# A change to a kernel

A Trainium2 kernel in raw Bass. Each change is traced through the code before it is run; then its result is given, and at the end why.

## The inputs

The reference program's inputs, by name, type and shape:

~~~text
x: float32 [2048, 512]
adj: float32 [2048, 2048]
L1_gnn_W: float32 [8, 512, 64]
L1_gnn_a1: float32 [8, 64]
L1_gnn_a2: float32 [8, 64]
L1_gnn_W1: float32 [256, 512]
L1_gnn_b1: float32 [256]
L1_gnn_W2: float32 [128, 256]
L1_gnn_b2: float32 [128]
L1_gnn_W3: float32 [256, 128]
L1_gnn_b3: float32 [256]
L1_gnn_W4: float32 [512, 256]
L1_gnn_b4: float32 [512]
~~~

## The kernel

This version passes the check below. Parts that the changes do not touch are left out, as marked.

~~~python
from contextlib import ExitStack, nullcontext
import concourse.bass as bass
from concourse import mybir
F32 = mybir.dt.float32
F32R = mybir.dt.float32r
U8 = mybir.dt.uint8
ALU = mybir.AluOpType
ACT = mybir.ActivationFunctionType
AX_X = mybir.AxisListType.X
P = 128
N = 2048
F = 512
T = N // P
H = 8
# ... lines 15 to 17 left out
G8 = 8
# ... lines 19 to 30 left out
def refine_rsqrt(v, chain, count, d, root, y, tmp):
    v.reciprocal(y, root).then_inc(chain, 1)
    v.wait_ge(chain, count + 1)
    v.tensor_tensor(tmp, y, y, ALU.mult).then_inc(chain, 1)
    v.wait_ge(chain, count + 2)
    v.tensor_tensor(tmp, tmp, d, ALU.mult).then_inc(chain, 1)
    v.wait_ge(chain, count + 3)
    v.tensor_scalar(tmp, tmp, -0.5, 1.5, ALU.mult, ALU.add).then_inc(chain, 1)
    v.wait_ge(chain, count + 4)
    v.tensor_tensor(y, y, tmp, ALU.mult).then_inc(chain, 1)
# ... lines 41 to 49 left out
def load_half_rows(sp, rows, rows_loaded, adj_t, half, i, slot):
    sp.dma_start(rows[:, slot, :], adj_t[bass.ds(i * P, P), half * GW:(half + 1) * GW]
# ... lines 52 to 59 left out
def smooth_features(nc, ctx, sems, places, ring, bank, ident, G, rows, rows_loaded, x, adj, adj_t):
# ... lines 61 to 73 left out
    mv = sb("l0_mv", [P, T, 2])
    var = sb("l0_var", [P, T])
    root = sb("l0_root", [P, T])
    rstd = sb("l0_rstd", [P, T])
    nmr = sb("l0_nmr", [P, T])
    tmp = sb("l0_tmp", [P, T])
# ... lines 80 to 94 left out
    ln_chain = sem("l0_ln_chain")
# ... lines 96 to 164 left out
    def vector(v, ahead):
# ... lines 166 to 168 left out
        def statistics(c):
            lo, hi = CHUNKS[c]
            v.wait_ge(x_loaded[c], 16)
            for t in range(lo, hi):
                v.bn_stats(stats[:, t - lo, :], h[:, t, :]).then_inc(ln_chain, 1)
                link("stats", t)
        def variances(c):
            lo, hi = CHUNKS[c]
            for k in range(hi - lo):
                v.wait_ge(ln_chain, links["stats", lo + k])
                v.bn_aggr(mv[:, lo + k, :], stats[:, k, :]).then_inc(ln_chain, 1)
                link("mv", lo + k)
            v.wait_ge(ln_chain, links["mv", hi - 1])
            v.tensor_scalar(var[:, lo:hi], mv[:, lo:hi, 1], EPS, None, ALU.add).then_inc(var_ready, 1)
        def refine(c, n):
            part_of = slice(*CHUNKS[c])
            d, at, yy, to = var[:, part_of], root[:, part_of], rstd[:, part_of], tmp[:, part_of]
            if n == 0:
                v.wait_ge(ln_root, c + 1)
                v.reciprocal(yy, at).then_inc(ln_chain, 1)
                link("refined", c, 0)
                return
            v.wait_ge(ln_chain, links["refined", c, n - 1])
            if n == 1:
                v.tensor_tensor(to, yy, yy, ALU.mult).then_inc(ln_chain, 1)
            elif n == 2:
                v.tensor_tensor(to, to, d, ALU.mult).then_inc(ln_chain, 1)
            elif n == 3:
                v.tensor_scalar(to, to, -0.5, 1.5, ALU.mult, ALU.add).then_inc(ln_chain, 1)
            elif n == 4:
                v.tensor_tensor(yy, yy, to, ALU.mult).then_inc(ln_chain, 1)
            else:
                v.scalar_tensor_tensor(out=nmr[:, part_of], in0=mv[:, part_of, 0], scalar=-1.0,
# ... lines 202 to 204 left out
        def cut_lo(s):
            v.wait_ge(hi_ready, s + 1)
            v.tensor_tensor(s_lo[:, s % 2, :], step_source(s), s_hi[:, s % 2, :].bitcast(F32),
                            ALU.subtract).then_inc(lo_ready, 1)
        def cut_x_lo(s):
            i, count, hi, lo = x_of(s)
            v.wait_ge(x_hi_ready, count + 1)
            v.scalar_tensor_tensor(out=lo, in0=h[:, i, :], scalar=dinv[:, i, :], in1=hi.bitcast(F32),
                                   op0=ALU.mult, op1=ALU.subtract).then_inc(x_ready, 1)
        def add_now(i):
# ... lines 215 to 220 left out
            v.scalar_tensor_tensor(out=now[:, slot, :], in0=rows[:, slot, :], scalar=1.0,
                                   in1=now[:, slot, :], op0=ALU.mult, op1=ALU.add,
                                   accum_out=part[:, i, 0:1]).then_inc(summed, 1)
        def add_kept(i):
            if i == 0:
                v.wait_ge(sums_loaded[0], 32)
            v.scalar_tensor_tensor(out=kept_half(i), in0=rows_k[:, i % SLOTS, :], scalar=1.0,
                                   in1=kept_half(i), op0=ALU.mult, op1=ALU.add,
                                   accum_out=part[:, i, 1:2]).then_inc(summed, 1)
        def degree(i):
            v.wait_ge(summed, 2 * i + 2)
            v.tensor_scalar(deg[:, i, :], part[:, i, 0:1], part[:, i, 1:2], 2.0, ALU.add,
                            ALU.add).then_inc(deg_ready, 1)
# ... lines 234 to 237 left out
        def invert(i):
            v.wait_ge(root_ready, i + 1)
            v.reciprocal(y[:, i, :], droot[:, i, :]).then_inc(inv_chain, 1)
# ... lines 241 to 244 left out
        def correct(i):
            v.wait_ge(inv_chain, INV * i + 2)
            v.tensor_scalar(ytmp[:, i, :], ytmp[:, i, :], -0.25, 1.5, ALU.mult,
                            ALU.add).then_inc(inv_chain, 1)
# ... lines 249 to 365 left out
        for k in range(G8):
# ... lines 367 to 369 left out
            v.scalar_tensor_tensor(out=G[:, n, :], in0=bank[k][:], scalar=hdinv[:, n, :],
                                   in1=G[:, n, :], op0=ALU.mult, op1=ALU.add).then_inc(g_done, 1)
        v.wait_ge(part_kept, G8)
        for s in range(FIRST_LATE + 1, STEPS):
# ... lines 374 to 376 left out
            if k < G8:
# ... lines 378 to 382 left out
                v.scalar_tensor_tensor(out=G[:, k, :], in0=G[:, k, :], scalar=hdinv[:, k, :],
                                       in1=base[:, k % 2, :], op0=ALU.mult, op1=ALU.add
# ... lines 385 to 387 left out
        for k in range(G8):
            wait_for_sum(v, STEPS - 1, k)
            v.scalar_tensor_tensor(out=G[:, k, :], in0=bank[k][:], scalar=hdinv[:, k, :],
                                   in1=G[:, k, :], op0=ALU.mult, op1=ALU.add).then_inc(g_done, 1)
    def scalar(a):
        def take_ln_root(c):
            part_of = slice(*CHUNKS[c])
            a.wait_ge(var_ready, c + 1)
            a.activation(root[:, part_of], var[:, part_of], ACT.Sqrt).then_inc(ln_root, 1)
        def normalise(c, lo, hi):
            a.wait_ge(norm_ready, c + 1)
            for t in range(lo, hi):
                a.activation(h[:, t, :], h[:, t, :], ACT.Relu, bias=nmr[:, t:t + 1],
                             scale=rstd[:, t:t + 1]).then_inc(h_ready, 1)
# ... lines 402 to 417 left out
        normalise(0, 0, 1)
        a.wait_ge(summed, 1)
        cut_hi(0)
        normalise(0, 1, 2)
        take_root(0)
        normalise(0, 2, 3)
        cut_x_hi(0)
        normalise(0, 3, 4)
# ... lines 426 to 437 left out
        normalise(1, 4, 6)
        cut_hi(7)
        take_root(6)
        normalise(1, 6, 8)
# ... lines 442 to 450 left out
        normalise(2, 8, 10)
# ... lines 452 to 454 left out
        normalise(2, 10, 12)
        for i in range(9, T):
# ... lines 457 to 459 left out
            if i < 13:
                normalise(3, i + 3, i + 4)
# ... lines 462 to 464 left out
    def gpsimd(p):
        p.memset(ident[:], 0.0).then_inc(ident_made, 1)
        p.wait_ge(ident_made, 1)
        p.affine_select(out=ident[:], in_=ident[:], compare_op=ALU.not_equal, fill=1.0, base=0,
# ... lines 469 to 517 left out
def in_turns(count, *stages):
    for k in range(count + max(lag for _, lag in stages)):
        yield k
        for work, lag in stages:
            if 0 <= k - lag < count:
                work(k - lag, (k - lag) % 2)
def spread_and_project(nc, sems, first, ring, bank, G, rows, rows_loaded, mask, wh, e, fac, args, ident, x, adj_t, w,
# ... lines 525 to 528 left out
    with ExitStack() as ctx:
# ... lines 530 to 539 left out
        mv = sb("l1_mv", [P, T, 2], side="right")
        var = sb("l1_var", [P, T], side="right")
        root = sb("l1_root", [P, T], side="right")
        tmp = sb("l1_tmp", [P, T], side="right")
        rstd = sb("l1_rstd", [P, T], side="right")
        nmr = sb("l1_nmr", [P, T], side="right")
# ... lines 546 to 558 left out
        ln_chain = sem("l1_ln_chain")
# ... lines 560 to 562 left out
        dst_top = sb("l2_dst_top", [P, 1, H], side="right")
        tile_top = sb("l2_tile_top", [P, H], side="right")
        top = sb("l2_top", [H, 1], side="right")
        ones = sb("l2_ones", [H, P], side="right")
        top_on_diagonal = sb("l2_top_on_diagonal", [H, H], side="right")
# ... lines 568 to 584 left out
        top_ready = sem("l2_top_ready")
# ... lines 586 to 591 left out
        args_ready = sem("l2_args_ready")
# ... lines 593 to 597 left out
        s_n, d_m = e[:, :, 0:H], e[:, :, H:2 * H]
# ... lines 599 to 602 left out
        def sync(sp, spread_scores, keep_wh, e_late):
# ... lines 604 to 610 left out
            for n, a in enumerate((a1, a2)):
                row = a.rearrange("h d -> (h d)").rearrange("(o f) -> o f", o=1)
                sp.dma_start(a_b[:, n, :], row.to_broadcast([P, F])).then_inc(w_loaded, 16)
            def load_turn(g, j, shift):
                for r in range(SLOTS):
                    sp.wait_ge(lo_ready, T * g + SLOTS * j + r + 1 - SLOTS)
                    sp.wait_ge(mask_done, T * g + SLOTS * j + r + 1 - SLOTS)
                    load_half_rows(sp, rows, rows_loaded, adj_t, g, SLOTS * j + r + shift, r)
            for g in range(2):
                for j in range(1 - g, HALF_TURNS):
                    load_turn(g, j, G8)
                with sp.Fori(HALF_TURNS, T // SLOTS) as j:
                    load_turn(g, j, -G8)
            sp.wait_ge(x1_done, T)
            sp.dma_start(x1_store.rearrange("(t p) f -> p t f", p=P), x1[:]).then_inc(x1_stored, 16)
            def store_e(q):
                sp.wait_ge(e_copied, q + 1)
                sp.dma_start(e_rows[:, q * 512:(q + 1) * 512], turned_e(q, e_late)).then_inc(stored if q >= 2 else first_stored, 16)
            store_e(0)
            sp.wait_ge(first_stored, 16)
            spread_scores(0)
            keep_wh(0)
            keep_wh(1)
            keep_wh(2)
            store_e(1)
            sp.wait_ge(first_stored, 32)
            spread_scores(1)
            keep_wh(3)
            store_e(2)
            store_e(3)
            sp.wait_ge(stored, 32)
            sp.wait_ge(x1_stored, 16)
        def scalar(a, between):
            first_scalar(a)
            def cut_first():
                for r in range(SLOTS):
                    a.wait_ge(rows_loaded[r], 16 * (T // SLOTS) + 16)
                    if r < 2:
                        a.wait_ge(first_slot_free, 2 * T + r + 1)
                    a.wait_ge(slot_free, r + 1)
                    a.activation(a_hi[:, r % 2, :], rows[:, r, :], ACT.Copy).then_inc(hi_ready, 1)
            def cut_hi(g, turns):
                with a.Fori(*turns) as j:
                    for r in range(SLOTS):
                        a.wait_ge(rows_loaded[r], 16 * (T // SLOTS * (1 + g) + j) + 16)
                        a.wait_ge(slot_free, T * g + SLOTS * j + r + 1 - g)
                        if g and r == 1:
                            a.wait_ge(acc_done, G8)
                        a.activation(a_hi[:, r % 2, :], rows[:, r, :], ACT.Copy).then_inc(hi_ready, 1)
            def roots(g):
                half = slice(G8 * g, G8 * (g + 1))
                a.wait_ge(var_ready, g + 1)
                a.activation(root[:, half], var[:, half], ACT.Sqrt).then_inc(ln_root, 1)
            cut_first()
            cut_hi(0, (1, T // SLOTS))
            a.wait_ge(slot_free, T + 1)
            cut_hi(1, (0, 3))
            roots(0)
            cut_hi(1, (3, T // SLOTS))
            def cut_turned(t, b):
                a.wait_ge(turned, t + 3)
                a.wait_ge(wh_summed, t + 1)
                if t == 1:
                    a.wait_ge(acc_done, 2 * G8)
                a.activation(g_hi[:, b, :], bank[b][:], ACT.Copy).then_inc(t_hi_ready, 1)
            def normalise(t, b):
                a.wait_ge(turned, t + 1)
                a.activation(h2[:, b, :], x1[:, t, :], ACT.Relu, bias=nmr[:, t:t + 1],
                             scale=rstd[:, t:t + 1]).then_inc(h_ready, 1)
            def take_wh(t, b):
                a.wait_ge(wh_summed, t + 3)
                a.activation(wh[:, t, :, 0:HD], per_head(bank[2 + b][:]), ACT.Copy).then_inc(wh_ready, 1)
            a.sem_inc(wh_ready, 2)
            a.wait_ge(norm_ready, 1)
            a.wait_ge(mask_done, 2 * T)
# ... lines 686 to 692 stand in the diff
                    a.activation(tmp[:, 0:G8], root[:, 0:G8], ACT.Exp, scale=0.0).then_inc(table_loaded, 1)
                if k == G8:
                    a.wait_ge(norm_ready, 2)
                    a.wait_ge(x1_done, T)
                between(k)
        def factors(a, n):
            tiles = GROUPS[n]
            a.wait_ge(args_ready, n + 1)
            a.activation(fac["A"][:, tiles, :], args[0][:, tiles, :], ACT.Exp).then_inc(fac_ready, 1)
            a.activation(fac["C"][:, tiles, :], args[0][:, tiles, :], ACT.Exp, scale=SLOPE).then_inc(fac_ready, 1)
        def last_wh(a):
            a.wait_ge(wh_summed, T + 2)
            a.activation(wh[:, T - 1, :, 0:HD], per_head(bank[2 + (T - 1) % 2][:]), ACT.Copy).then_inc(wh_ready, 1)
        def late_factors(a):
            a.wait_ge(args_ready, 5)
            a.activation(args[2][:], args[1][:], ACT.Relu, scale=SLOPE - 1.0).then_inc(args_ready, 1)
            a.wait_ge(args_ready, 6)
            a.activation(args[1][:], args[1][:], ACT.Relu, scale=1.0 - SLOPE).then_inc(args_ready, 1)
            a.activation(fac["B"][:], args[2][:], ACT.Exp, scale=-1.0).then_inc(fac_ready, 1)
            a.wait_ge(args_ready, 7)
            a.activation(fac["D"][:], args[1][:], ACT.Exp, scale=-1.0).then_inc(fac_ready, 1)
        def late_scores(a, q, e_late):
            a.wait_ge(e_turned, q + 1)
            a.wait_ge(e_copied, q)
            a.activation(turned_e(q, e_late), bank[4 + q % 2][0:2 * H, :], ACT.Copy).then_inc(e_copied, 1)
        def gpsimd(p, between):
            first_gpsimd(p)
            p.sem_inc(prod_ready, 1)
            def products(t, b):
                p.wait_ge(wh_ready, t + 3)
                p.wait_ge(e_ready, 2 * t + 2)
                for n in range(2 if t < OWN else 1):
                    p.tensor_tensor(per_head(prod[:, b, n, :]), wh[:, t, :, 0:HD], per_head(a_b[:, n, :]),
                                    ALU.mult).then_inc(prod_ready, 1)
            p.wait_ge(w_ready, 2)
            for t in range(T - 1):
                products(t, t % 2)
                between(t)
        def vector(v, choose_early):
            def tile(j, r):
                if isinstance(j, int):
                    return (SLOTS * j + r + G8) % T
                return SLOTS * j + r - G8
            def cut(g, j, r):
                early = g == 0 and isinstance(j, int) and j == 0 and r < 2
                i, s, b = tile(j, r), T * g + SLOTS * j + r, r % 2
                if early:
                    v.wait_ge(first_slot_free, 2 * T + r + 1)
                v.wait_ge(slot_free, s + 1 if g == 0 or (j, r) == (0, 0) else s)
                if g and (j, r) == (0, 1):
                    v.wait_ge(acc_done, G8)
                v.tensor_copy(g_hi[:, b, :], G[:, i, :]).then_inc(g_chain, 1)
                v.wait_ge(g_chain, s + 1)
                v.tensor_tensor(g_lo[:, b, :], G[:, i, :], g_hi[:, b, :].bitcast(F32),
                                ALU.subtract).then_inc(g_ready, 1)
                v.wait_ge(hi_ready, s + 1)
                v.tensor_tensor(a_lo[:, b, :], rows[:, r, :], a_hi[:, b, :].bitcast(F32),
                                ALU.subtract).then_inc(lo_ready, 1)
                if not early:
                    mark(g, j, r)
            def mark(g, j, r):
                i = tile(j, r)
                v.tensor_scalar(mask[:, i, g * GW:(g + 1) * GW], rows[:, r, :], 0.0, None,
                                ALU.is_gt).then_inc(mask_done, 1)
            def add_y(g, banks=range(G8)):
                for k in banks:
                    n = G8 * g + k
                    v.wait_ge(acc_done, n + 1)
                    v.tensor_tensor(x1[:, n, :], bank[k][:], x1[:, n, :], ALU.add).then_inc(x1_done, 1)
            def statistics(t):
                v.wait_ge(x1_done, t + 1)
                v.bn_stats(stats[:, t, :], x1[:, t, :]).then_inc(stats_done, 1)
            def variances(g):
                half = slice(G8 * g, G8 * (g + 1))
                for t in range(G8 * g, G8 * (g + 1)):
                    v.wait_ge(stats_done, t + 1)
                    v.bn_aggr(mv[:, t, :], stats[:, t, :]).then_inc(mv_done, 1)
                v.wait_ge(mv_done, G8 * (g + 1))
# ... lines 771 to 792 stand in the diff
                v.wait_ge(ln_root, g + 1)
                refine_rsqrt(v, ln_chain, 5 * g, var[:, half], root[:, half], rstd[:, half], tmp[:, half])
                v.scalar_tensor_tensor(out=nmr[:, half], in0=mv[:, half, 0], scalar=-1.0,
                                       in1=rstd[:, half], op0=ALU.mult, op1=ALU.mult
                                       ).then_inc(norm_ready, 1)
            def ahead():
                v.wait_ge(first_g_done, G8)
                cut(0, 0, 0)
            first_vector(v, ahead)
            cut(0, 0, 1)
            mark(0, 0, 0)
            mark(0, 0, 1)
            v.memset(wh[:, :, :, HD:HE], 1.0)
            def mix(j):
                n, k = j // KC, j % KC
                if j == 0:
                    v.wait_ge(w_loaded, 16 * (KC + 2))
                if j < 2 * KC:
                    v.tensor_tensor(wh[:, j, :, 0:HD], w_f[:, k, :, :], per_head(a_b[:, n, :]), ALU.mult
                                    ).then_inc(w_chain, 1)
                if j:
                    n, k = (j - 1) // KC, (j - 1) % KC
                    v.wait_ge(w_chain, 2 * j - 1 if j > 1 else 1)
                    v.tensor_reduce(wa[:, k, n * H:(n + 1) * H], wh[:, j - 1, :, 0:HD], AX_X, ALU.add
                                    ).then_inc(w_chain, 1)
            for s in range(2, G8):
                cut(0, s // SLOTS, s % SLOTS)
                mix(s - 2)
            v.wait_ge(first_g_done, 2 * G8)
            with v.Fori(HALF_TURNS, T // SLOTS) as j:
                for r in range(SLOTS):
                    cut(0, j, r)
            cut(1, 0, 0)
            v.wait_ge(x_loaded, 16)
            add_y(0)
            for s in range(1, 2 * SLOTS):
                cut(1, s // SLOTS, s % SLOTS)
                if s <= G8 // 2:
                    statistics(2 * s - 2)
                    statistics(2 * s - 1)
                else:
                    mix(s + 1)
            variances(0)
            w_rows = w_f[:].rearrange("p k h d -> p k (h d)")
            v.tensor_copy(w_hi[:], w_rows).then_inc(w_chain, 1)
            for r in range(SLOTS):
                cut(1, 2, r)
                if r == 0:
                    v.wait_ge(w_chain, 4 * KC + 1)
                    v.tensor_tensor(w_lo[:], w_rows, w_hi[:].bitcast(F32), ALU.subtract).then_inc(w_ready, 1)
                    v.tensor_copy(wa_hi[:], wa[:]).then_inc(w_chain, 1)
                if r == 1:
                    v.wait_ge(w_chain, 4 * KC + 2)
                    v.tensor_tensor(wa_lo[:], wa[:], wa_hi[:].bitcast(F32), ALU.subtract).then_inc(w_ready, 1)
            norms(0)
            for r in range(SLOTS):
                cut(1, 3, r)
            add_y(1, range(0, 5))
            def cut_turned(t, b):
                v.wait_ge(t_hi_ready, t + 1)
                v.tensor_tensor(g_lo[:, b, :], bank[b][:], g_hi[:, b, :].bitcast(F32),
                                ALU.subtract).then_inc(t_lo_ready, 1)
            def reduce_part(t, b, n):
                v.tensor_reduce(e[:, t, n * H:(n + 1) * H], per_head(prod[:, b, n, :]),
                                AX_X, ALU.add).then_inc(e_ready, 1)
            def reduce_e(t, b):
                if t < OWN:
                    for n in range(2):
                        v.wait_ge(prod_ready, 2 * t + n + 2)
                        reduce_part(t, b, n)
                elif t == OWN:
                    v.wait_ge(wh_ready, t + 3)
                    v.wait_ge(e_ready, 2 * t + 2)
                    v.tensor_tensor(per_head(prod[:, b, 1, :]), wh[:, t, :, 0:HD], per_head(a_b[:, 1, :]),
                                    ALU.mult).then_inc(own_prod, 1)
                    v.wait_ge(own_prod, 1)
                    reduce_part(t, b, 1)
                else:
                    v.wait_ge(top_steps, 3)
                    v.tensor_copy(e[:, t, :], bank[7][:, 0:2 * H]).then_inc(e_ready, 2)
                    v.wait_ge(e_ready, 2 * t + 5)
            def take_e_t(q):
                v.wait_ge(e_turned, q + 1)
                v.tensor_copy(turned_e(q), bank[4 + q % 2][0:2 * H, :]).then_inc(e_copied, 1)
            v.sem_inc(e_ready, 4)
            v.wait_ge(ident_made, 2)
            v.memset(ones[:], 1.0).then_inc(top_ready, 1)
            def late_chain(t, b):
                if t == 4:
                    variances(1)
                if t == 5 or t == 6:
                    for n in range(3 * t - 15, 3 * t - 12):
                        late_norms(n)
# ... lines 886 to 900 stand in the diff
                    v.tensor_copy(dst_top[:, 0, :], bank[7][:, 2 * P:2 * P + H]).then_inc(top_ready, 1)
                    v.wait_ge(top_ready, 5)
                    exponents(0)
                if t == 10:
                    exponents(1)
                if t == 14:
                    exponents(2)
                if t in EARLY_Q:
                    choose_early(EARLY_Q[t])
            for k in in_turns(T, (cut_turned, 0), (late_chain, 0), (first_top, 0), (reduce_e, 2)):
                if k == 6:
                    v.wait_ge(e_ready, 2 * 4 + 4)
                    v.tensor_reduce(tile_top[:], d_m[:, GROUPS[0], :].rearrange("p t h -> p h t"), AX_X, ALU.max
                                    ).then_inc(top_ready, 1)
                if k == T:
                    choose_early(EARLY_Q[T])
                if k == 2:
                    add_y(1, range(5, G8))
                if 2 <= k < 5:
                    for t in ((0, 1, 2), (3, 4, 5), (6, 7))[k - 2]:
                        statistics(G8 + t)
                if k in (8, 13):
                    take_e_t((k - 8) // 5)
            exponents(3)
            v.wait_ge(prod_ready, 2 * OWN + 2)
            reduce_part(OWN, OWN % 2, 0)
        def late_args(v):
            v.wait_ge(e_ready, 2 * T + 4)
            v.scalar_tensor_tensor(out=args[1][:], in0=s_n, scalar=1.0, in1=dst_top[:].to_broadcast([P, T, H]),
                                   op0=ALU.mult, op1=ALU.add).then_inc(args_ready, 1)
        def check_range(v, safe):
            v.wait_ge(args_ready, 4)
            v.tensor_reduce(safe[:], args[0][:, 4:T, :].rearrange("p t h -> p (t h)"), AX_X, ALU.max).then_inc(chain, 1)
            v.wait_ge(chain, 1)
            v.tensor_scalar(safe[:], safe[:], CAP, None, ALU.is_le).then_inc(chain, 1)
            v.wait_ge(chain, 2)
        def tensor(pe):
            def turn(t, b):
                pe.wait_ge(h_ready, t + 1)
                for k in range(KC):
                    cols = slice(k * P, (k + 1) * P)
                    mm = pe.transpose(bank[b][:, cols], h2[:, b, cols], ident[:])
                mm.then_inc(turned, 1)
            pe.sem_inc(slot_free, 2)
            pe.sem_inc(turned, 2)
            pe.sem_inc(wh_summed, 2)
            first_tensor(pe)
            pe.wait_ge(ident_made, 2)
            def products(s, b, g, first, last, turns={}):
                pe.wait_ge(g_ready, s + 1)
                pe.wait_ge(lo_ready, s + 1)
                for k in range(G8):
                    if first and g == 0:
                        pe.wait_ge(first_g_done, G8 + k + 1)
                    if first and g == 1:
                        pe.wait_ge(x1_done, k + 1)
                    cols = slice(k * P, (k + 1) * P)
                    mm = split_product(pe, bank[k][:], a_hi[:, b, cols], a_lo[:, b, cols],
                                       g_hi[:, b, :], g_lo[:, b, :], first)
                    if last:
                        mm.then_inc(acc_done, 1)
                    if k in turns:
                        pe.wait_ge(x1_done, G8 + turns[k] + 1)
                        turn(turns[k], turns[k])
                if not last:
                    mm.then_inc(slot_free, 1)
            for g in range(2):
                products(T * g, 0, g, True, False)
                with pe.Fori(0, T // 2 - 1) as j:
                    products(T * g + 2 * j + 1, 1, g, False, False)
                    products(T * g + 2 * j + 2, 0, g, False, False)
                products(T * g + T - 1, 1, g, False, True, {4: 0, 6: 1} if g else {})
            def project(t, b):
                def early_steps(k):
# ... lines 975 to 980 stand in the diff
                        pe.matmul(bank[7][:, 2 * P:2 * P + H], ones[:], top_on_diagonal[:], start=True, stop=True
                                  ).then_inc(top_steps, 1)
                pe.wait_ge(t_hi_ready, t + 1)
                pe.wait_ge(wh_ready, t + 1)
                if t == T - 1:
                    pe.wait_ge(t_lo_ready, T)
                    sum_last_e(b)
                for k in range(KC):
                    x_k = g_hi[:, b, k * P:(k + 1) * P]
                    pe.matmul(bank[2 + b][:], x_k, w_hi[:, k, :], start=k == 0, stop=False, skip_group_check=True)
                    pe.matmul(bank[2 + b][:], x_k, w_lo[:, k, :], start=False, stop=False, skip_group_check=True)
                    early_steps(k)
                pe.wait_ge(t_lo_ready, t + 1)
                for k in range(KC):
                    mm = pe.matmul(bank[2 + b][:], g_lo[:, b, k * P:(k + 1) * P], w_hi[:, k, :], start=False,
                                   stop=k == KC - 1, skip_group_check=True)
                mm.then_inc(wh_summed, 1)
            def sum_last_e(b):
                pe.wait_ge(top_ready, 5)
                for k in range(KC):
                    cols = slice(k * P, (k + 1) * P)
                    mm = split_product(pe, bank[7][:, 0:2 * H], g_hi[:, b, cols], g_lo[:, b, cols],
                                       wa_hi[:, k, :], wa_lo[:, k, :], k == 0)
                mm.then_inc(top_steps, 1)
            pe.wait_ge(x1_done, G8 + 4)
            pe.wait_ge(w_ready, 2)
            def turn_e(tiles):
                for t in tiles:
                    q = t // 4
                    if t % 4 == 0 and q >= 2:
                        pe.wait_ge(e_copied, q - 1)
                    if t % 4 == 0:
                        pe.wait_ge(e_ready, 2 * (t + 4) + 4)
                    mm = pe.transpose(bank[4 + q % 2][0:2 * H, (t % 4) * P:(t % 4 + 1) * P], e[:, t, :], ident[:])
                    if t % 4 == 3:
                        mm.then_inc(e_turned, 1)
            def turn_more(t, b):
                if t > 1:
                    turn(t, b)
            for k in in_turns(T, (turn_more, 0), (project, 1)):
                if k == 7:
                    turn_e(range(0, 4))
                if k == 11:
                    turn_e(range(4, 8))
            turn_e(range(8, 12))
        def last_turns(pe):
            pe.wait_ge(e_copied, 2)
            for t in range(12, T):
                if t == 12 or t == OWN:
                    pe.wait_ge(e_ready, 2 * (OWN if t < OWN else T) + 4)
                mm = pe.transpose(bank[5][0:2 * H, (t % 4) * P:(t % 4 + 1) * P], e[:, t, :], ident[:])
            mm.then_inc(e_turned, 1)
        return ((sync, vector, scalar, gpsimd, tensor), (late_args, check_range, last_wh, factors, late_factors, late_scores, last_turns),
                (wh_summed, wh_ready, e_ready, e_copied), x1_stored, (first_stored, stored), fac_ready, len(EARLY_Q))
def attend_and_finish(nc, before, bank, wh, e, mask, ident, adj, e_rows, fac, wh_store, x1_store, weights, weight_parts, small, out):
    with ExitStack() as ctx:
        def sb(name, shape, dt=F32):
            return ctx.enter_context(nc.sbuf_tensor(name, shape, dt))
        def sem(name):
            return ctx.enter_context(nc.semaphore(name))
        GT = 4
        QW = GT * P
        QUAD = 4
        MR = 2 * QUAD
        PW = 4 * HE
        A_HI, A_LO, C_HI, C_LO = range(4)
        FIRST = ((0, 6), (1, 6), (2, 2), (3, 2))
        BOTH_C = slice(2 * HE, 6 * HE)
        def of_head(which, head):
            first, step = FIRST[which]
            start = (first + step * head) * HE
            return slice(start, start + HE) if isinstance(head, int) else bass.ds(start, HE)
        def of_sums(which, hh):
            start = of_head(which, hh).start - hh * PW
# ... lines 1055 to 1073 left out
        with ExitStack() as later:
            exact = attend_exactly(nc, ctx, later, bank, wh, e, ident, adj, e_rows, wh_store)
# ... lines 1076 to 1140 left out
        dense = Dense(nc, ctx, "l5", EARLY, bank, wh, ident, dense_buffers)
        again = Dense(nc, ctx, "l7", 0, bank, wh, ident, dense_buffers)
# ... lines 1143 to 1151 left out
        def combine(eng, r, tiles, hp):
# ... lines 1153 to 1157 left out
            def factor(f, hh):
                h = 2 * hp + hh
                return fac[f][:, tiles, h:h + 1].to_broadcast([P, GT, HE])
            def chosen(hh, n):
                a_hi, a_lo, c_hi, c_lo = (o_q[hh][:, :, of_sums(which, hh)] for which in (A_HI, A_LO, C_HI, C_LO))
                eng.wait_ge(q_bank_free, GT * (2 * r + hh + 2))
                eng.tensor_tensor(c_hi, c_hi, c_lo, ALU.add).then_inc(summed, 1)
                eng.tensor_tensor(a_hi, a_hi, a_lo, ALU.add).then_inc(summed, 1)
                follow(n + 2)
                eng.tensor_tensor(a_hi, a_hi, factor("B", hh), ALU.mult).then_inc(summed, 1)
            def finish(hh, n):
                a_hi, c_hi = (o_q[hh][:, :, of_sums(which, hh)] for which in (A_HI, C_HI))
                eng.tensor_tensor(m_hi[:, :, hh, :], m_hi[:, :, hh, :], c_hi,
                                  ALU.subtract).then_inc(summed, 1)
# ... lines 1172 to 1175 left out
                eng.tensor_tensor(wh[:, tiles, 2 * hp + hh, :], a_hi, m_hi[:, :, hh, :],
                                  ALU.add).then_inc(summed, 1)
            def first_head():
                chosen(0, 0)
                eng.wait_ge(m_bank_free, GT * (r + 2))
                eng.tensor_tensor(m_hi, m_hi, m_lo, ALU.add).then_inc(summed, 1)
# ... lines 1182 to 1192 left out
        with nc.Block() as block:
            @block.sync
            def _(sp):
                def load_src(r):
                    for hh in range(2):
# ... lines 1198 to 1200 left out
                        sp.dma_start(src[:, hh, :], row.to_broadcast([P, QW])).then_inc(src_loaded[hh], 16)
# ... lines 1202 to 1207 left out
                for r in range(2, LAST + 1):
                    load_src(r)
                    if r == LAST - 2:
# ... lines 1211 to 1217 left out
                        sp.dma_start(b4_s[:, 0, :], b4.rearrange("(o f) -> o f", o=1).to_broadcast([P, F])
# ... lines 1219 to 1241 left out
            def _(v):
# ... lines 1243 to 1318 left out
                v.tensor_reduce(fine_sum[:], fine[:].rearrange("p n o -> p (n o)"), AX_X, ALU.add
# ... lines 1320 to 1388 left out
            def _(a):
# ... lines 1390 to 1470 left out
                for k in range(2):
                    a.wait_ge(second_whole_ready, k + 1)
                    half = slice(k * G8, (k + 1) * G8)
                    a.activation(parts[0][:, half, of_head(C_HI, 1)], second_c[:, half, :], ACT.Copy
# ... lines 1475 to 1577 left out
            def _(p):
                def first_product(k):
                    tiles = slice(k * QUAD, (k + 1) * QUAD)
                    p.wait_ge(fac_ready, 2 * k + 1)
                    p.tensor_tensor(first_whole(0, k), wh[:, tiles, 0, :],
                                    fac["A"][:, tiles, 0:1].to_broadcast([P, QUAD, HE]),
                                    ALU.mult).then_inc(first_whole_ready, 1)
                def first_rest(k, n):
                    tiles = slice(k * QUAD, (k + 1) * QUAD)
                    p.wait_ge(first_hi, 2 * k + 2 - n)
                    p.tensor_tensor(parts[0][:, tiles, of_head((A_LO, C_LO)[n], 0)], first_whole(n, k),
                                    parts[0][:, tiles, of_head((A_HI, C_HI)[n], 0)].bitcast(F32),
                                    ALU.subtract).then_inc(first_lo, 1)
# ... lines 1591 to 1609 left out
                def second_rest(which, tiles):
                    p.tensor_tensor(parts[0][:, tiles, of_head((A_LO, C_LO)[which], 1)], (second_a, second_c)[which][:, tiles, :],
                                    parts[0][:, tiles, of_head((A_HI, C_HI)[which], 1)].bitcast(F32),
                                    ALU.subtract).then_inc(second_lo, 1)
# ... lines 1614 to 1622 left out
                for half in halves:
                    p.tensor_tensor(second_c[:, half, :], wh[:, half, 1, :],
                                    fac["C"][:, half, 1:2].to_broadcast([P, G8, HE]), ALU.mult).then_inc(second_whole_ready, 1)
                for k, half in enumerate(halves):
                    p.wait_ge(second_hi, k + 1)
                    second_rest(1, half)
                p.tensor_tensor(second_a, wh[:, :, 1, :], fac["A"][:, :, 1:2].to_broadcast([P, T, HE]),
# ... lines 1630 to 1634 left out
                for hp in range(H // 2):
                    def cut_and_combine(r, k, b, hp=hp):
                        more = hp + 1 < H // 2
                        first_head, second_head = combine(p, r, bass.ds(2 * GT * k + GT * b, GT), hp)
                        if more:
# ... lines 1640 to 1642 left out
                            p.tensor_tensor(whole[:], wh[:, :, head, :].rearrange("p t o e -> p t (o e)"),
                                            fac["AC"[b]][:, :, head].to_broadcast([P, T, HE]),
# ... lines 1645 to 1647 left out
                        if not more and r == LAST - 2:
                            p.wait_ge(w_hi_ready, 1)
                            p.tensor_tensor(w1_lo[:], w1_s[:], w1_hi[:].bitcast(F32), ALU.subtract
# ... lines 1651 to 1654 left out
                        if not more and r == LAST:
                            p.wait_ge(w_hi_ready, 4)
                            for dst, src_w, hi in ((w2_lo, w2_s, w2_hi), (w3_lo, w3_s, w3_hi), (w4_lo, w4_s, w4_hi)):
                                p.tensor_tensor(dst[:], src_w[:], hi[:].bitcast(F32), ALU.subtract
# ... lines 1659 to 1661 left out
                        if more:
# ... lines 1663 to 1665 left out
                            p.tensor_tensor(part[:, :, of_head((A_LO, C_LO)[b], k)], whole[:],
                                            part[:, :, of_head((A_HI, C_HI)[b], k)].bitcast(F32),
                                            ALU.subtract).then_inc(part_lo, 1)
# ... lines 1669 to 1846 left out
def attend_exactly(nc, ctx, tiles, bank, wh, e, ident, adj, e_rows, wh_store):
# ... lines 1848 to 1858 left out
    top = sb("l6_top", [P, 1])
# ... lines 1860 to 1874 left out
    def sync(sp):
        sp.dma_start(wh[:].rearrange("p t h e -> p t (h e)"),
                     wh_store.rearrange("(t p) f -> p t f", p=P)).then_inc(wh_loaded, 16)
        def load(t, unit, h):
# ... lines 1879 to 1881 left out
            sp.dma_start(dst[:], e_rows[H + h:H + h + 1, :].to_broadcast([P, N])).then_inc(dst_loaded, 16)
        units(sp, load)
    def vector(v):
        v.sem_inc(kept, 1)
        def score(t, unit, h):
            if h == 0:
# ... lines 1888 to 1890 left out
                v.tensor_scalar(shut[:], rows[:], -NEG, NEG, ALU.mult, ALU.add).then_inc(masked, 1)
                v.wait_ge(masked, 2 * t + 2)
            v.wait_ge(dst_loaded, 16 * unit + 16)
            v.tensor_scalar(z[:], dst[:], e[:, bass.ds(t, 1), h], None, ALU.add).then_inc(scored, 1)
# ... lines 1895 to 1900 left out
            v.tensor_tensor(z[:], z[:], shut[:], ALU.add).then_inc(scored, 1)
            v.wait_ge(scored, 6 * unit + 4)
            v.tensor_reduce(top[:], z[:], AX_X, ALU.max).then_inc(scored, 1)
            v.wait_ge(scored, 6 * unit + 5)
            v.tensor_scalar(z[:], z[:], top[:], None, ALU.subtract).then_inc(scored, 1)
# ... lines 1906 to 1920 left out
    def tensor(pe):
        pe.wait_ge(wh_loaded, 16)
        def average(t, unit, h):
            pe.wait_ge(exp_done, unit + 1)
            for k in range(4):
                for b in range(4):
                    m = 4 * k + b
                    mm = pe.transpose(bank[k][:, b * P:(b + 1) * P], probs[:, m * P:(m + 1) * P], ident[:])
# ... lines 1929 to 1936 left out
class Dense:
# ... lines 1938 to 1943 left out
    def __init__(self, nc, ctx, tag, early, bank, wh, ident, tiles):
        def sem(name):
            return ctx.enter_context(nc.semaphore(f"{tag}_{name}"))
        self.early, self.bank, self.wh, self.ident = early, bank, wh, ident
# ... lines 1948 to 2010 left out
    def whole_to(self, layer, c, m, acc):
        at = (layer, c, m)
        return self.whole[:, self.OTHERS.index(at), :] if at in self.OTHERS else acc
    def shares(self, v, c, count=1, fine=None, checked=None):
# ... lines 2015 to 2020 left out
        v.reciprocal(self.share[:, n, :], self.share[:, n, :]).then_inc(self.share_ready, 1)
        v.wait_ge(self.share_ready, turn + 2)
    def average_tile(self, v, i):
        j = i - self.GT * self.early
        z = self.wh[:, i, :, 0:HD]
        v.tensor_tensor(z, z, self.share[:, i * H:(i + 1) * H, :].to_broadcast([P, H, HD]), ALU.mult
# ... lines 2027 to 2031 left out
    def elu_tile(self, v, i):
# ... lines 2033 to 2035 left out
        v.scalar_tensor_tensor(out=self.packed[:, i, :].rearrange("p (h d) -> p h d", h=H),
                               in0=self.last_neg[:, j % 2, :, :], scalar=-1.0, in1=z, op0=ALU.add,
                               op1=ALU.max).then_inc(self.last_enc_ready, 1)
    def elu_chunk(self, v, c):
        tiles = range(self.GT * c, self.GT * (c + 1))
# ... lines 2041 to 2045 left out
    def take_lo(self, v, c, k):
        v.wait_ge(self.hi_ready, KC * c + k + 1)
        v.tensor_tensor(self.enc_t_lo[c % 2][:, k, :], self.bank[self.TURN_BANKS[k % 2]][:],
                        self.enc_t_hi[c % 2][:, k, :].bitcast(F32), ALU.subtract).then_inc(self.lo_ready, 1)
    def finish_row(self, v, c, t):
        v.wait_ge(self.pool_done, c + 1 if c < self.NCH - 1 else c + 1 + len(self.OTHERS))
        for n, cols in enumerate(self.columns(c, t)):
            v.wait_ge(self.rows_done, self.GT * c + t + 1 + n)
            v.tensor_tensor(self.res[c % 2][:, t, cols], self.row_bank(c, t, n)[:, cols], self.res[c % 2][:, t, cols],
                            ALU.add).then_inc(self.out_ready, 1)
    def add_bias(self, p, c):
        res = self.res[c % 2]
        p.wait_ge(self.x_loaded[c % 2], 16 * (c // 2) + 16)
        p.tensor_tensor(res[:], res[:], self.b4_s[:].to_broadcast([P, self.GT, F]), ALU.add).then_inc(self.pool_done, 1)
    def other_rests(self, p):
        p.wait_ge(self.o2_ready, 2 * 2 + 2)
        p.tensor_tensor(self.o2[1][:], self.whole[:, 0, :], self.o2[0][:].bitcast(F32), ALU.subtract
                        ).then_inc(self.pool_done, 1)
        p.wait_ge(self.o1_ready, 2 * self.K1 * 3 + 2)
        p.tensor_tensor(self.o1[1][:, 3 % 2, 0, :], self.whole[:, 1, :], self.o1[0][:, 3 % 2, 0, :].bitcast(F32),
                        ALU.subtract).then_inc(self.pool_done, 1)
# ... lines 2067 to 2069 left out
    def average_chunk(self, p, c):
        n = self.GT * H // 2
        p.wait_ge(self.share_ready, 2 * c + 2)
        for k, z in enumerate(self.halves(c)):
            share = self.share[:, (2 * c + k) * n:(2 * c + k + 1) * n, :]
            p.tensor_tensor(z, z, share.to_broadcast([P, n, HD]), ALU.mult).then_inc(self.averaged, 1)
    def elu_early(self, v, c, t):
# ... lines 2077 to 2079 left out
        v.scalar_tensor_tensor(out=self.packed[:, i, :].rearrange("p (h d) -> p h d", h=H), in0=neg, scalar=-1.0,
                               in1=self.wh[:, i, :, 0:HD], op0=ALU.add, op1=ALU.max).then_inc(self.enc_ready, 1)
# ... lines 2082 to 2116 left out
    def rest1(self, v, c, m):
        v.wait_ge(self.o1_ready, 2 * (self.K1 * c + m) + 2)
        v.tensor_tensor(self.o1[1][:, c % 2, m, :], self.bank[self.SUM1_BANKS[m]][:],
                        self.o1[0][:, c % 2, m, :].bitcast(F32), ALU.subtract).then_inc(self.rest_ready, 1)
    def rest2(self, v, c):
        v.wait_ge(self.o2_ready, 2 * c + 2)
        v.tensor_tensor(self.o2[1][:], self.bank[self.SUM2_BANKS[c]][:], self.o2[0][:].bitcast(F32),
                        ALU.subtract).then_inc(self.rest_ready, 1)
    def rest3(self, v, c, m):
        v.wait_ge(self.o3_ready, 2 * (self.K3 * c + m) + 2)
        v.tensor_tensor(self.o3[1][:, c % 2, m, :], self.bank[self.SUM3_BANKS[m]][:],
                        self.o3[0][:, c % 2, m, :].bitcast(F32), ALU.subtract).then_inc(self.rest_ready, 1)
    def turn(self, pe, c, k):
# ... lines 2130 to 2135 left out
        for t in range(self.GT):
            mm = pe.transpose(self.bank[self.TURN_BANKS[k % 2]][:, t * P:(t + 1) * P],
                              self.packed[:, self.GT * c + t, k * P:(k + 1) * P], self.ident[:])
# ... lines 2139 to 2195 left out
def build(nc, x, adj, adj_t, w, a1, a2, w1_t, b1, w2_t, b2, w3_t, b3, w4_t, b4, out):
# ... lines 2197 to 2200 left out
    with ExitStack() as ctx:
        def sb(name, shape, dt=F32, within=ctx):
            return within.enter_context(nc.sbuf_tensor(name, shape, dt))
        bank = [ctx.enter_context(nc.psum_tensor(f"bank{k}", [P, 512], F32)) for k in range(8)]
        ident = sb("ident", [P, P])
# ... lines 2206 to 2208 left out
        args = [sb(f"args{k}", [P, T, H]) for k in range(3)]
# ... lines 2210 to 2223 left out
        first = smooth_features(nc, smooth, ctx, places, ring, bank, ident, G, rows, rows_loaded, x, adj, adj_t)
# ... lines 2225 to 2233 left out
        before = spread_and_project(nc, ctx, first, ring, bank, G, rows, rows_loaded, mask, wh, e, fac, args, ident,
                                    x, adj_t, w, a1, a2, e_rows, x1_store)
        smooth.close()
        attend_and_finish(nc, before, bank, wh, e, mask, ident, adj, e_rows, fac, wh_store, x1_store,
# ... lines 2238 to 2256 left out
~~~

## The check

Each version is built for the chip and then run in the instruction-level simulator with its race detector on. The run must end, and the outputs must be finite and agree with the reference within bounds. A version can fail by a data race, a semaphore race, a deadlock, NaN or inf, wrong values, a read of memory that it has not written, or a refusal by the build. The simulator fills memory that was never written with NaN and refuses most reads of bytes that still belong to an earlier tile.

## Change 1, to the kernel above

~~~diff
--- before.py
+++ after.py
@@ -686,7 +686,12 @@
             def take_early_wh(t, b):
                 if t < T - 1:
                     take_wh(t, b)
-            for k in in_turns(T, (normalise, 0), (cut_turned, 1), (take_early_wh, 2)):
+            def cut_more(t, b):
+                if t < T - 1:
+                    cut_turned(t, b)
+            for k in in_turns(T, (normalise, 0), (cut_more, 1), (take_early_wh, 2)):
+                if k == T:
+                    cut_turned(T - 1, (T - 1) % 2)
                 if k == 6:
                     roots(1)
                 if k == 7:
@@ -771,22 +776,31 @@
                 v.tensor_scalar(var[:, half], mv[:, half, 1], EPS, None, ALU.add).then_inc(var_ready, 1)
             def late_norms(n):
                 half = slice(G8, T)
-                d, y, at = var[:, half], rstd[:, half], tmp[:, half]
+                d, y = var[:, half], rstd[:, half]
+                y_bank, at_bank = (bank[7][:, 3 * P + G8 * k:3 * P + G8 * (k + 1)] for k in range(2))
                 if n == 0:
                     v.wait_ge(ln_root, 2)
                     v.reciprocal(y, root[:, half]).then_inc(ln_chain, 1)
+                    v.reciprocal(y_bank, root[:, half]).then_inc(ln_chain, 1)
                     return
-                v.wait_ge(ln_chain, 5 + n)
+                v.wait_ge(ln_chain, 6 + n)
                 if n == 1:
-                    v.scalar_tensor_tensor(out=at, in0=y, scalar=-0.5, in1=y, op0=ALU.mult, op1=ALU.mult).then_inc(ln_chain, 1)
+                    v.scalar_tensor_tensor(out=at_bank, in0=y_bank, scalar=-0.5, in1=y, op0=ALU.mult, op1=ALU.mult
+                                           ).then_inc(ln_chain, 1)
                 elif n == 2:
-                    v.scalar_tensor_tensor(out=at, in0=at, scalar=1.0, in1=d, op0=ALU.mult, op1=ALU.mult).then_inc(ln_chain, 1)
+                    v.scalar_tensor_tensor(out=at_bank, in0=at_bank, scalar=1.0, in1=d, op0=ALU.mult, op1=ALU.mult
+                                           ).then_inc(ln_chain, 1)
                 elif n == 3:
-                    v.scalar_tensor_tensor(out=at, in0=at, scalar=1.0, in1=y, op0=ALU.mult, op1=ALU.mult).then_inc(ln_chain, 1)
+                    v.scalar_tensor_tensor(out=at_bank, in0=at_bank, scalar=1.0, in1=y, op0=ALU.mult, op1=ALU.mult
+                                           ).then_inc(ln_chain, 1)
                 elif n == 4:
-                    v.scalar_tensor_tensor(out=y, in0=y, scalar=1.5, in1=at, op0=ALU.mult, op1=ALU.add).then_inc(ln_chain, 1)
+                    v.scalar_tensor_tensor(out=y_bank, in0=y, scalar=1.5, in1=at_bank, op0=ALU.mult, op1=ALU.add
+                                           ).then_inc(ln_chain, 1)
+                    v.scalar_tensor_tensor(out=y, in0=y, scalar=1.5, in1=at_bank, op0=ALU.mult, op1=ALU.add
+                                           ).then_inc(ln_chain, 1)
                 else:
-                    v.scalar_tensor_tensor(out=nmr[:, half], in0=mv[:, half, 0], scalar=-1.0, in1=y,
+                    v.wait_ge(ln_chain, 12)
+                    v.scalar_tensor_tensor(out=nmr[:, half], in0=mv[:, half, 0], scalar=-1.0, in1=y_bank,
                                            op0=ALU.mult, op1=ALU.mult).then_inc(norm_ready, 1)
             def norms(g):
                 half = slice(G8 * g, G8 * (g + 1))
@@ -886,15 +900,16 @@
             def exponents(n):
                 tiles = GROUPS[n]
                 v.wait_ge(e_ready, 2 * 4 * (n + 1) + 4 if n < 3 else 2 * T + 3)
-                top_t = dst_top[:].to_broadcast([P, 4, H])
-                v.scalar_tensor_tensor(out=args[0][:, tiles, :], in0=d_m[:, tiles, :], scalar=1.0, in1=top_t,
-                                       op0=ALU.mult, op1=ALU.subtract).then_inc(args_ready, 1)
+                top_at = bank[7][:, 2 * P:2 * P + H].rearrange("p (o h) -> p o h", o=1) if n < 3 else dst_top[:]
+                v.scalar_tensor_tensor(out=args[0][:, tiles, :], in0=d_m[:, tiles, :], scalar=1.0,
+                                       in1=top_at.to_broadcast([P, 4, H]), op0=ALU.mult, op1=ALU.subtract
+                                       ).then_inc(args_ready, 1)
             def first_top(t, b):
                 if t == 7:
                     v.wait_ge(top_steps, 1)
                     v.tensor_reduce(top[:], bank[7][0:H, 0:P], AX_X, ALU.max).then_inc(top_ready, 1)
                     v.wait_ge(top_ready, 3)
-                    v.scalar_tensor_tensor(out=top_on_diagonal[:], in0=ident[0:H, 0:H], scalar=top[:], in1=ident[0:H, 0:H],
+                    v.scalar_tensor_tensor(out=top_on_diagonal[:], in0=bank[7][0:H, P:P + H], scalar=top[:], in1=ident[0:H, 0:H],
                                            op0=ALU.mult, op1=ALU.mult).then_inc(top_ready, 1)
                 if t == 8:
                     v.wait_ge(top_steps, 2)
@@ -975,6 +990,7 @@
                     if t == 6 and k == 1:
                         pe.wait_ge(x1_done, T)
                         pe.wait_ge(top_ready, 2)
+                        pe.transpose(bank[7][0:H, P:P + H], ident[0:H, 0:H], ident[0:H, 0:H])
                         pe.transpose(bank[7][0:H, 0:P], tile_top[:], ident[:]).then_inc(top_steps, 1)
                     if t == 7 and k == 3:
                         pe.wait_ge(top_ready, 4)
~~~

### Trace

1. Hunks in order.
 - Scalar loop: `cut_turned` for tile 15 moves from the lag-1 stage at k = 16 into the body of k = 16. It touches bank[1], g_hi slot 1 and `t_hi_ready`.
 - `late_norms`: `tmp` is replaced by `at_bank` (bank[7] columns 392 to 399) and a copy of y goes to `y_bank` (columns 384 to 391), on all 128 partitions. `ln_chain` counts move.
 - `exponents`: for n < 3, in1 becomes bank[7] columns 256 to 263.
 - `first_top` at t = 7: in0 becomes bank[7][0:8, 128:136].
 - TensorE `early_steps` at t = 6, k = 1: an added transpose of `ident[0:H, 0:H]` into that place.

2. Scalar move. `in_turns` yields k before its stages, so tile 15 is now cut at the start of the k = 16 body, ahead of `between(16)`. It waits `turned` ≥ 18 and `wh_summed` ≥ 16. `turned` starts at 2, so 18 means turn(15) is done. `wh_summed` starts at 2, so 16 means project(13) is done. TensorE issues project(13) at its k = 14 and turn(15) at k = 15. project(13) needs `wh_ready` ≥ 14, which take_wh(11) gives on Scalar at k = 13, already issued. `cut_more` skips tile 15, so the increments of `t_hi_ready` remain 16. What `between(16)` issues is left out. The printed waits form no cycle.

3. `ln_chain` counts. norms(0) leaves 5. n = 0 adds two: 6 (y) and 7 (y_bank). n = 1 waits 6 + 1 = 7, then 8; n = 2 waits 8, then 9; n = 3 waits 9, then 10; n = 4 waits 10 and adds 11 and 12; n = 5 waits 11 and then `v.wait_ge(ln_chain, 12)`. Every read-after-write on VectorE therefore has its semaphore. In n = 4 the second instruction overwrites y, which the first reads; that is a write after an earlier read with no wait between them, and the second op also reads y itself. `norm_ready` follows the wait for 12, so Scalar sees the final rstd.

4. Arithmetic. at = -0.5·y·y, then ·d, then ·y, then y·1.5 + at: the same Newton step as before. nmr = -mean·y_bank, and y_bank holds the refined y. Values hold.

5. Operand legality. Each `scalar_tensor_tensor` has one tensor in PSUM: n = 1 has y_bank and y, n = 2 has at_bank and d, n = 3 has at_bank and y, n = 4 has y and at_bank, n = 5 has mv and y_bank. The Trainium skill's page on PSUM says a second PSUM tensor input reads as zeros; none occurs here. Writes are fp32, so the 4-byte rule holds. `exponents` has `d_m` in SBUF and bank[7] in PSUM; `first_top` has bank[7] and `ident`, with `top` a pointer scalar.

6. Who writes the new reads? bank[7][0:8, 128:136] is written by the added transpose, issued before the transpose that increments `top_steps`. Matmuls complete in program order, so `top_steps` ≥ 1 covers both. Identity transposed is identity, so `top_on_diagonal` keeps its value. Columns 256 to 263 come from the t = 7 matmul, and the t = 8 branch waits `top_steps` ≥ 2 before exponents(0). The data are present.

7. Does `sum_last_e` collide with exponents(1) or (2), which now read bank[7] at t = 10 and 14? It is issued after `pe.wait_ge(t_lo_ready, T)`, met by VectorE's cut_turned(15) at k = 15, which sits after exponents(2) (k = 14) in VectorE's FIFO. exponents(3) reads `dst_top`. That pair is ordered.

8. Does `late_norms` share bank[7] in time with TensorE? The first uses are n = 0 to 2 at t = 5. Earlier TensorE work there is the g = 1 accumulation, which `add_y(1, range(5, G8))` at k = 2 reads after `acc_done`. The next TensorE work there is `early_steps` of project(6), gated by `pe.wait_ge(top_ready, 2)`. `top_ready` is 1 from the memset of `ones`; 2 comes from the `tile_top` reduction in the body of VectorE's k = 6, after late_chain(5). So n = 0 to 2 are ordered.

9. The second batch is n = 3, 4, 5 in late_chain(6). VectorE order at k = 6: body (`tile_top`, `top_ready` → 2), then cut_turned(6), then late_norms(3), (4), (5). Thus `top_ready` reaches 2 before these instructions. What else could hold TensorE back? project(6) needs:
 - `t_hi_ready` ≥ 7: Scalar's cut_turned(6), at Scalar k = 7, waits only turn(6) and project(4).
 - `wh_ready` ≥ 7: take_wh(4), which needs project(4).
 - `x1_done` ≥ 16: from k = 2.
 - project(5)'s `t_lo_ready` ≥ 6: VectorE k = 5.
 - turn_e(0 to 3): `e_ready` ≥ 12, reduce_e(3) at VectorE k = 5.
 - turn(7): `h_ready` ≥ 8. Scalar first waits for `norm_ready` ≥ 2 at k = 8, too late to gate this.
 The wait for `t_lo_ready` ≥ 7 stands after the k loop of project(6), so it follows the transposes. No wait on TensorE's path covers late_norms(3) to (5).

10. And the other direction: does VectorE wait for the transposes? late_norms(3) to (5) wait only on `ln_chain`; `top_steps` is first waited for at t = 7. So nothing orders the two sides.

11. Timing of the overlap. Both sides start from `t_hi_ready` = 7: VectorE runs one 512-column subtraction and then four small operations on bank[7]; TensorE runs four 512-column matmuls and then two transposes into bank[7] partitions 0 to 7. The windows are of like length, so meeting is plausible.

12. Do disjoint columns save it? VectorE touches 384 to 399, TensorE 0 to 135, with quadrant 0 common. The PSUM page says that a TensorE write and a VectorE access to one bank × quadrant collide whatever the columns, and are not arbitrated. Disjoint columns do not close this. The earlier version kept this chain in SBUF `tmp`, so the pair is new.

13. Weighing. Counts, arithmetic, operand rules and initialised reads all close. What remains is the pair of step 9: `late_norms(3..5)` on VectorE against the transposes at t = 6, k = 1, unordered in both directions in one bank and quadrant. The forecast is a PSUM bank conflict reported as a race; the remaining doubt is whether the detector holds accesses of disjoint columns against each other when their times differ.

Verdict before the run: it fails with a data race (chance of passing: 30 in 100).

### Result

The version failed with a data race.

~~~text
PsumBankConflict: PSUM bank conflict (core 0): PE WRITE(bank7) and the earlier DVE WRITE(bank7) both use PSUM bank 7, partitions 0-31, and nothing orders them: the earlier instruction is DVE instruction #532 and engine PE is only synchronized with DVE instructions through #530.
Prior Instruction I-1599 : DVE TensorScalarPtr wait:S[l1_ln_chain]>=9 out=[dt.float32@bank7_set+392:[[512, 128], [1, 8]]] in=[dt.float32@bank7_set+392:[[512, 128], [1, 8]], 1, dt.float32@l1_rstd_set+8:[[16, 128], [1, 8]]] op0=AluOpType.mult reverse0=False op1=AluOpType.mult reverse1=False apply_transpose=False is_tensor_scalar_addr=False is_scalar_tensor_tensor=True is_tensor_tensor_scan=False negate_second_output=False  update:S[l1_ln_chain]++1
Current Instruction I-7943 :  PE Matmult wait:S[l2_top_ready]>=2 out=[dt.float32@bank7_set+128:[[512, 8], [1, 8]]] in=[dt.float32@ident_set:[[128, 8], [1, 8]], dt.float32@ident_set:[[128, 8], [1, 8]]] start_tensor_calc=True stop_tensor_calc=True is_transpose=True tile_size=(32, 32) tile_position=(0, 0) 
~~~

## Trying a fix

Steps 9 and 10 found this: DVE #532, waiting `l1_ln_chain` >= 9, is `late_norms(3)`; PE I-7943, writing bank 7 column 128, is the added transpose. Its `top_ready` >= 2 covers only `tile_top`, #530. PE must also wait for `late_norms(5)`, the last bank reader.

~~~diff
--- before.py
+++ after.py
@@ -991,4 +991,5 @@
                         pe.wait_ge(x1_done, T)
                         pe.wait_ge(top_ready, 2)
+                        pe.wait_ge(norm_ready, 2)
                         pe.transpose(bank[7][0:H, P:P + H], ident[0:H, 0:H], ident[0:H, 0:H])
                         pe.transpose(bank[7][0:H, 0:P], tile_top[:], ident[:]).then_inc(top_steps, 1)
~~~

`norm_ready` reaches 2 only from `late_norms(5)`, so both transposes follow every VectorE access of the chain. No cycle forms: before it VectorE needs only its `cut_turned(6)`, whose `t_hi_ready` >= 7 `project(6)` already awaits. No count changes. Later bank 7 pairs are ordered by `top_steps`, `top_ready` and `t_lo_ready`. The main risk is a second conflict in left-out lines. Chance of passing: 88 in 100.

The patched version passed the check.

The pass confirms that the added wait ends the conflict; the patched version was not run on a chip. It cures the fault, and orders the rest of `project(6)` after the second batch. "PE must also wait" is too strong: `late_norms(3)` could wait for `top_steps` ≥ 1 instead (not run).

## Why change 1 failed

The rule is on the Trainium skill's page on PSUM: accesses of two engines to one bank and quadrant need an order, whatever the columns. The earlier kernel also transposed `tile_top` into bank 7, but its chain stood in SBUF `tmp`, which protected it.

A chip would be at risk too (not run): by that page an overlap in time raises `PSUM_COLLISION`, and most of a colliding VectorE write is dropped.

The trace in hindsight. The forecast was right, and by the true cause. Steps 9 and 10 decided it. The result settles step 13's doubt, since the checker does hold disjoint columns of one bank against each other. It also agrees with step 8: the blamed write belongs to the second batch, not to n = 0 to 2. Step 11's "windows are of like length" was a guess that the check did not need. Step 2 left `between(16)` open, as its lines are not printed; the patched version keeps the moved `cut_turned` and passes. No second fault showed.

To carry over. When scratch moves from SBUF into a PSUM bank that another engine also reads or writes, check each access for an order against that engine's accesses to the same bank and quadrant; disjoint columns do not replace it.
